# A change to a kernel

A Trainium2 kernel in raw Bass. Each change is traced through the code before it is run; then its result is given, and at the end why.

## The inputs

From the reference program:

~~~python
kernel_name = 'mk_seq_preln_d1_jaxref_r8_15c86d'
~~~

The reference program's inputs, by name, type and shape:

~~~text
L0_attn_x: float32 [32, 256, 128]
L0_attn_W_hg: float32 [384, 128]
L0_attn_b_hg: float32 [384]
L0_attn_W_out: float32 [128, 192]
L0_attn_b_out: float32 [128]
L0_attn_h0: float32 [192]
L0_ffn_ln1_g: float32 [128]
L0_ffn_ln1_b: float32 [128]
L0_ffn_ln2_g: float32 [128]
L0_ffn_ln2_b: float32 [128]
L0_ffn_Wq: float32 [128, 128]
L0_ffn_Wk: float32 [128, 128]
L0_ffn_Wv: float32 [128, 128]
L0_ffn_Wo: float32 [128, 128]
L0_ffn_Wg: float32 [128, 8]
L0_ffn_W1: float32 [8, 128, 512]
L0_ffn_b1: float32 [8, 512]
L0_ffn_W2: float32 [8, 512, 128]
L0_ffn_b2: float32 [8, 128]
~~~

## The kernel

This version passes the check below. Parts that the changes do not touch are left out, as marked.

~~~python
from contextlib import ExitStack
import numpy as np
import concourse.bass as bass
from concourse import mybir
ALU = mybir.AluOpType
ACT = mybir.ActivationFunctionType
AX = mybir.AxisListType
F32 = mybir.dt.float32
F16 = mybir.dt.float16
I32 = mybir.dt.int32
U32 = mybir.dt.uint32
P = 128
D = 128
NB, SL = 32, 256
T = NB * SL
NT = T // P
NG = NT // 4
NO = NT // 8
# ... lines 19 to 22 left out
H, DH = 16, 8
NE, F = 8, 512
FC = F // P
BS = 256
# ... lines 27 to 29 left out
OCT0 = [q // 4 for q in SEQ0]
BLK0 = [0]
for q0, q1 in zip(SEQ0, SEQ0[1:]):
    BLK0.append(BLK0[-1] + -(-(2 * (q1 - q0) * SL // BS + NE - 1) // 4) * 4)
NBLK = BLK0[-1]
HN, HBLK = TILE0[1], BLK0[1]
# ... lines 36 to 38 left out
C_ID = 0
# ... lines 40 to 42 left out
def constants():
# ... lines 44 to 47 left out
    blocks = np.arange(NBLK, dtype=np.float32)[None]
    edge = np.zeros((4, 4, 2, SL), np.float16)
    edge[:, :, 1, :] = MUL
    return c, edge.reshape(4, -1), blocks
def layer_kernel(nc, x, w_hg, b_hg, w_out, b_out, h0, g1, be1, g2, be2, wq, wk, wv, wo, wg, w1, b1,
# ... lines 53 to 59 stand in the diff
    with ctx:
        def sb(name, shape, dt=F32):
            return ctx.enter_context(nc.sbuf_tensor(name, shape, dt))
        def sem(name):
            return ctx.enter_context(nc.semaphore(name))
        bank = [ctx.enter_context(nc.psum_tensor(f"bank{k}", [P, 512], F32)) for k in range(8)]
        cst = sb("cst", [P, C_END])
        ident = cst[:, C_ID:C_ID + P]
        blkn = sb("blkn", [1, NBLK])
        ones = sb("ones", [P, P])
        X = sb("X", [P, NT, D])
        HT = sb("HT", [P, T])
# ... lines 72 to 77 stand in the diff
        ssum, sdif, sm2, sq = (sb(n, [P, 8]) for n in ("ssum", "sdif", "sm2", "sq"))
        mean = [sb(f"mean{s}", [P, 8]) for s in range(2)]
        vv, rr, nmr = ([sb(f"{n}{s}", [P, 2, 8]) for s in range(2)] for n in ("vv", "rr", "nmr"))
        mhalf = sb("mhalf", [P, 2, 8])
        xh = [sb(f"xh{s}", [P, 8, D]) for s in range(2)]
        whg = sb("whg", [P, 2, 2 * DI], F16)
        bhg = sb("bhg", [P, 2, NCH])
        bh2 = sb("bh2", [P, 2, NCH])
        wout = sb("wout", [P, NCH, D])
        bo16 = sb("bo16", [P, 2, D], F16)
        h0s = sb("h0s", [P, NCH])
# ... lines 89 to 94 stand in the diff
        wos = sb("wos", [P, D])
        wgs = sb("wgs", [P, NE])
        b1s = sb("b1s", [P, NE * FC])
        b2s = sb("b2s", [P, NE, D])
        wst = [sb(f"wst{s}", [P, F]) for s in range(2)]
        w1h, w1l, w2h, w2l = (sb(n, [P, NE, F], F16) for n in ("w1h", "w1l", "w2h", "w2l"))
        QK = [sb(f"QK{s}", [P, 4, 2, SL], F16) for s in range(4)]
        VA = [sb(f"VA{s}", [P, 16, 64]) for s in range(2)]
        arena = sb("arena", [P, 6976])
        at = [0]
        def view(n, dt=F32):
            words = n if dt == F32 else n // 2
            v = arena[:, at[0]:at[0] + words]
            at[0] += words
            assert at[0] <= 6976
            return v if dt == F32 else v.bitcast(dt)
# ... lines 111 to 114 left out
        w3_in = zflat[:, 6528:6528 + 3 * D].rearrange("p (a d) -> p a d", a=3)
        bo32 = zflat[:, 6912:6912 + D]
        bo_hi = zflat[:, 7040:7040 + D // 2].bitcast(F16)
        ot = [view(NCH * 512).rearrange("p (c t) -> p c t", c=NCH) for _ in range(2)]
        zero = view(512)
        at[0] = 0
        hl = [view(2 * 4 * SL, F16).rearrange("p (b c t) -> p b c t", b=2, c=4) for _ in range(2)]
        htg = [view(2 * 512, F16).rearrange("p (c t) -> p c t", c=2) for _ in range(2)]
        at[0] = 0
        PT = [view(512) for _ in range(8)]
        CT = view(512).rearrange("p (a t) -> p a t", a=2)
        nmax = [view(2 * H).rearrange("p (t h) -> p t h", t=2) for _ in range(2)]
        nmt = [view(SL, F16)[0:H, :] for _ in range(2)]
        rden = view(2 * H).rearrange("p (t h) -> p t h", t=2)
        CN = view(2 * D).rearrange("p (t d) -> p t d", t=2)
        CNT = view(SL)
        at[0] = 0
        MT = [view(2 * 512) for _ in range(2)]
        at[0] = 2048
        by_pair = [view(HN * NE) for _ in range(9)]
        by_token = [view(HN) for _ in range(9)]
        w_2, dif = by_token[5:7]
        tot, off, nblk, endb, cnti = (view(NE) for _ in range(5))
        blkc = view(HBLK * NE)[0:1, :].rearrange("p (b e) -> p b e", e=NE)
        blkf = sb("blkf", [1, HBLK])
        blke = sb("blke", [1, NBLK], I32)
        cntn = sb("cntn", [P, NE], I32)
# ... lines 142 to 151 stand in the diff
        YB = [view(2 * D).rearrange("p (h d) -> p h d", h=2) for _ in range(2)]
        at[0] = 0
        gat = [Z, MH]
        ob = [view(4 * D).rearrange("p (n d) -> p n d", n=4) for _ in range(2)]
        cmb = view(4 * D).rearrange("p (n d) -> p n d", n=4)
# ... lines 157 to 161 left out
        more_in = sem("more_in")
        x_in = [sem(f"x_in{k}") for k in range(NO)]
# ... lines 164 to 166 left out
        rows_clear = sem("rows_clear")
# ... lines 168 to 216 left out
        st_done = sem("st_done")
# ... lines 218 to 225 left out
        x3_ready = sem("x3_ready")
        wst_in = [sem(f"wst_in{k}") for k in range(2)]
# ... lines 228 to 235 left out
        mh_ready = sem("mh_ready")
# ... lines 237 to 241 left out
        exp6 = sem("exp6")
        idx_ready = sem("idx_ready")
        tab_ready = sem("tab_ready")
        route_done = sem("route_done")
# ... lines 246 to 253 stand in the diff
        down_done = sem("down_done")
        yb_ready = sem("yb_ready")
        yb_out = [sem(f"yb_out{k}") for k in range(2)]
        gat_in = [sem(f"gat_in{k}") for k in range(1 + GRP0[2] - GRP0[1])]
# ... lines 258 to 264 stand in the diff
        LEAD = 26
        def flat(ap):
            return ap.rearrange("p a d -> p (a d)")
        def tiles(buf, i):
            return buf[:, 4 * i:4 * i + 4, :]
        def octet(buf, j):
            return buf[:, 8 * j:8 * j + 8, :]
        def used(eng, sem_, n):
            if not isinstance(n, int) or n >= 1:
                eng.wait_ge(sem_, n)
        def blocks(eng, first, body, second_part=None):
            for b in range(first, 4):
                body(b, b % 4)
            cut = HBLK // 4 - 2
            for r0, r1 in ((1, cut), (cut, NBLK // 4 - 2)) if second_part else ((1, NBLK // 4 - 2),):
                if second_part and r0 == cut:
                    second_part()
                with eng.Fori(r0, r1) as r:
                    for q in range(4):
                        body(4 * r + q, q)
            for b in range(NBLK - 8, NBLK):
                body(b, b % 4)
        def exists(b):
            return not isinstance(b, int) or 0 <= b < NBLK
        block = ctx.enter_context(nc.Block())
        @block.sync
        def _(sp):
            def load_x(j):
                sp.dma_start(octet(X, j), x_tok[:, 8 * j:8 * j + 8, :]).then_inc(x_in[j], 16)
            def par(dst, src):
                sp.dma_start(dst, src, allow_slow_non_contiguous=True).then_inc(params_in, 16)
            def per_channel(h, col, src):
                for c, lo, hi, u, at_ in ((0, 0, 64, 0, 0), (1, 64, 96, 0, 0), (1, 0, 32, 1, 32), (2, 32, 96, 1, 0)):
                    par(col[64 * h + at_:64 * h + at_ + hi - lo, :, c:c + 1], src[lo:hi, u::2])
            def more(dst, src):
                sp.dma_start(dst, src).then_inc(more_in, 16)
            load_x(0)
            sp.dma_start(cst[:, :], const).then_inc(const_in, 16)
            load_x(1)
            sp.dma_start(whg_in, w_hg).then_inc(hg_in, 16)
            load_x(2)
            load_x(3)
            for k, src in enumerate((wq, wk, wv)):
                sp.dma_start(w3_in[:, k, :], src).then_inc(qkv_in, 16)
            load_x(4)
            load_x(5)
            sp.wait_ge(preset, 2)
            for r in range(4):
                sp.dma_start(bo32[32 * r:32 * r + 1, :], b_out).then_inc(bout_in, 16)
# ... lines 314 to 319 left out
            for k, src in enumerate((g1, be1, g2, be2)):
                par(aff[:, k:k + 1], src)
# ... lines 322 to 324 left out
            more(b1s[:, :], b1)
            more(b2s[:, :, :], b2.rearrange("(a e) d -> a e d", a=1).broadcast_to([P, NE, D]))
            sp.wait_ge(x_in[NO - 1], 16)
            sp.wait_ge(zero_ready, 1)
# ... lines 329 to 335 stand in the diff
            for i in range(NG):
                sp.wait_ge(hi_ready, i + 1)
                sp.wait_ge(lo_ready, i + 1)
                sp.dma_start(hl_dram[2 * i:2 * i + 2].rearrange("b p c t -> p b (c t)"),
                             hl[i % 2].rearrange("p b c t -> p b (c t)")).then_inc(hl_out[i % 2], 16)
            def load_qk(n):
                k = n // 2
                sp.wait_ge(hl_out[k % 2], 16 * (k // 2 + 1))
                if n >= 4:
                    sp.wait_ge(st_done, 16 * (n - 4) + 16)
                else:
                    sp.wait_ge(edge_in, 64)
                for r, (q, k) in enumerate(((0, 2), (1, 2), (0, 3))):
                    sp.dma_start(QK[n % 4][r::4, :, :, :], hl_dram[n, :, q:k + 1:k - q, :]
                                 .rearrange("(m g) c t -> m g c t", g=4)).then_inc(qk_in[n % 4], 16)
            def load_max(n):
                sp.wait_ge(nmt_ready, n + 1)
                sp.dma_start(QK[n % 4][31::32, :, 0, :], nmt[n % 2])\
# ... lines 354 to 356 left out
            def load_weight(k):
                if k >= 2:
                    sp.wait_ge(wsplit, 2 * (k - 1))
                e = k % NE
                if k < NE:
                    sp.dma_start(wst[k % 2][:, :], w1[e]).then_inc(wst_in[k % 2], 16)
                else:
                    sp.dma_start(wst[k % 2][:, :].rearrange("p (c f) -> p c f", c=FC),
                                 w2[e].rearrange("(c f) d -> f c d", f=P)).then_inc(wst_in[k % 2], 16)
# ... lines 366 to 374 left out
            def store_block(b, s):
                sp.wait_ge(yb_ready, b + 1)
                sp.dma_start(ys[bass.ds(b * BS, BS), :].rearrange("(h p) d -> p h d", p=P), YB[s])\
                  .then_inc(yb_out[s], 16)
            blocks(sp, 0, lambda b, q: store_block(b, q % 2))
            for i in range(NG):
                sp.wait_ge(comb, i + 1)
                sp.dma_start(out_tok[:, 4 * i:4 * i + 4, :], ob[i % 2]).then_inc(o_out[i % 2], 16)
            for s in range(2):
                sp.wait_ge(o_out[s], 16 * NG // 2)
        @block.gpsimd
        def _(pool):
# ... lines 387 to 398 left out
            def normed1(j):
# ... lines 400 to 402 left out
                for t in range(4, 8):
                    last = scaled(xh[j % 2][:, t, :], X[:, 8 * j + t, :], j, 0, t)
                last.then_inc(xh1p, 1)
            nc.gpsimd.memset(bo32, 0.0).then_inc(preset, 1)
            nc.gpsimd.memset(zero, 0.0).then_inc(zero_ready, 1)
# ... lines 408 to 411 left out
            for j in range(NO):
                if j + 1 < NO:
# ... lines 414 to 418 left out
                if j == 3:
                    pool.wait_ge(whg_ready, 1)
                    nc.gpsimd.tensor_tensor(whg[:, 1, :], whg_in, whg[:, 0, :], ALU.subtract).then_inc(whg_ready, 1)
                if j == 4:
# ... lines 423 to 425 left out
                    for h in range(2):
# ... lines 427 to 429 left out
                        nc.gpsimd.tensor_tensor(bo16[64 * h + 32:64 * h + 33, 0, :], bo32[64 * h + 32:64 * h + 33, :],
                                                bo_hi[64 * h + 32:64 * h + 33, :], ALU.subtract).then_inc(bout_ready, 1)
                        pool.wait_ge(bout_ready, 2 * h + 2)
                if j == 5:
                    pool.wait_ge(qkv_in, 48)
                    for a in range(2):
                        for gp in range(2):
                            nc.gpsimd.tensor_copy(
                                w3[:, a, :].rearrange("p (j d g) -> p g j d", d=DH, g=4)[:, 2 * gp:2 * gp + 2, :, :],
# ... lines 439 to 444 stand in the diff
            for s in range(2):
                nc.gpsimd.memset(VA[s][:, :, :], 0.0).then_inc(pool_own, 1)
            pool.wait_ge(b3_done, 1)
            nc.gpsimd.tensor_scalar(w3[:, :, :], w3[:, :, :], aff[:, 0:1], 1.0, ALU.mult, ALU.mult)\
# ... lines 449 to 455 left out
            nc.gpsimd.tensor_tensor(w3l[:, :, :], w3[:, :, :], w3h[:, :, :], ALU.subtract).then_inc(w3_ready, 1)
# ... lines 457 to 461 left out
            def normed3(i):
# ... lines 463 to 466 left out
                for t in range(4):
                    k = 4 * (i % 2) + t
                    last = scaled(xh[j % 2][:, k, :], X[:, 4 * i + t, :], j, 1, k)
# ... lines 470 to 473 left out
            for j in range(NO):
                normed3(2 * j)
                normed3(2 * j + 1)
                if j + 1 < NO:
                    power3(j + 1)
            def expand(b):
# ... lines 480 to 482 left out
                src = V32[:, 2 * b:2 * b + 2, :].rearrange("p k (h e d) -> p (k h) e d", e=2, d=DH)
                dst = VA[b % 2][:, :, :].rearrange("p a c -> p (a c)")
                for gg in range(2):
                    last = nc.gpsimd.tensor_copy(
                        VA[b % 2][:, :, 48 * gg:48 * gg + DH], src[:, :, gg, :])
                    last.then_inc(va_ready, 1)
            def split_weight(k):
# ... lines 490 to 495 stand in the diff
            pool.wait_ge(rows_clear, 16 * (NBLK * BS // 512))
            expand(0)
            expand(1)
            for b in range(2, SEQ0[1]):
                expand(b)
                split_weight(b - 2)
            for k in range(SEQ0[1] - 2, 2 * NE):
                split_weight(k)
            def power5(j):
# ... lines 505 to 518 stand in the diff
            pool.wait_ge(mh_ready, OCT0[1])
            pool.wait_ge(idx_ready, 1)
            for b in range(SEQ0[1], NB):
# ... lines 522 to 534 stand in the diff
            pool.wait_ge(scattered[1], 32 * (NT - HN))
            for part in range(2):
                for s in range(2):
                    pool.wait_ge(yb_out[s], 8 * BLK0[part + 1])
# ... lines 539 to 544 stand in the diff
        @block.scalar
        def _(act):
            def copy(dst, src):
                return nc.scalar.activation(dst, src, ACT.Copy)
            def normed1(j):
# ... lines 550 to 552 left out
                for t in range(4):
                    last = nc.scalar.activation(xh[j % 2][:, t, :], X[:, 8 * j + t, :], ACT.Identity,
                                                bias=nmr[j % 2][:, 0, t:t + 1], scale=rr[j % 2][:, 0, t:t + 1])
                last.then_inc(xh1a, 1)
            def hi1(j):
                act.wait_ge(tp1, j + 1)
                for h in range(2):
                    last = copy(HTS[:, 0, 1024 * j + 512 * h:1024 * j + 512 * h + 512], bank[4 + 2 * (j % 2) + h][:, :])
                last.then_inc(xt_hi, 1)
            for j in range(NO):
# ... lines 563 to 565 left out
            hi1(NO - 1)
            act.wait_ge(b3_done, 1)
            copy(bqkv[:, :], bank[3][:, 0:3]).then_inc(b3_ready, 1)
            act.wait_ge(bias_ready, 1)
            nc.scalar.activation(h0g[:, :], h0s[:, :], ACT.Sigmoid).then_inc(h0_sig, 1)
            def gates(u):
# ... lines 572 to 576 left out
                nc.scalar.activation(sh[s], H_, ACT.Sigmoid, bias=bhg[:, 0, c:c + 1]).then_inc(sig_h, 1)
                act.wait_ge(hg_done, 2 * u + 2)
                nc.scalar.activation(zg[s], G_, ACT.Sigmoid, bias=bhg[:, 1, c:c + 1])
                nc.scalar.activation(ag[s], G_, ACT.Sigmoid, bias=bh2[:, 1, c:c + 1], scale=-1.0).then_inc(sig_g, 1)
            for u in range(NCH * NO):
                gates(u)
            def zed(i):
                j = i // 2
                act.wait_ge(nmr3, j + 1)
                for t in range(3):
                    k = 4 * (i % 2) + t
                    last = nc.scalar.activation(Z[:, 4 * i + t, :], X[:, 4 * i + t, :], ACT.Identity,
                                                bias=nmr[j % 2][:, 0, k:k + 1], scale=rr[j % 2][:, 0, k:k + 1])
                last.then_inc(z_act, 1)
            def hi3(i):
# ... lines 592 to 594 left out
                copy(htg[i % 2][:, 0, :], bank[6 + i % 2][:, :]).then_inc(ht_hi, 1)
# ... lines 596 to 613 left out
            def exp_step(t):
                act.wait_ge(st_done, t + 1)
# ... lines 616 to 619 left out
            def max_evac(n):
# ... lines 621 to 623 left out
                nc.scalar.activation(nmt[n % 2], bank[7][0:H, 0:SL], ACT.Copy, scale=1.0 / MUL)\
                    .then_inc(nmt_ready, 1)
            def ctx_evac(b):
# ... lines 627 to 629 left out
                copy(CT, bank[4 + b % 2][:, :].rearrange("p (a t) -> p a t", a=2)).then_inc(ct_ready, 1)
            def cnt_evac(b):
                act.wait_ge(cnt_done, b + 1)
                nc.scalar.activation(CNT, bank[6][:, 0:SL], ACT.Identity, bias=bqkv[:, 2:3]).then_inc(cnt_ready, 1)
            def attention(first, last):
                max_evac(first)
                for b in range(first, last + 1):
                    for c in range(16):
                        if b < last:
                            exp_step(16 * b + c)
                        if b > first and c == 3:
# ... lines 641 to 643 left out
                        if b > first and c == 10:
                            cnt_evac(b - 1)
            def normed5(j):
# ... lines 647 to 649 left out
                for t in range(4):
                    last = nc.scalar.activation(xh[j % 2][:, t, :], Z[:, 8 * j + t, :], ACT.Identity,
                                                bias=nmr[j % 2][:, 0, t:t + 1], scale=rr[j % 2][:, 0, t:t + 1])
                last.then_inc(xh5a, 1)
            def evac5(j):
                act.wait_ge(tp5, j + 1)
                if j >= 2:
                    act.wait_ge(lg_done, j - 1)
                for h in range(2):
                    last = nc.scalar.activation(MT[j % 2][:, 512 * h:512 * h + 512], bank[4 + 2 * (j % 2) + h][:, :],
                                                ACT.Identity, bias=aff[:, 3:4], scale=aff[:, 2:3])
                last.then_inc(mt_ready, 1)
# ... lines 662 to 668 stand in the diff
                attention(SEQ0[part], SEQ0[part + 1])
                for j in range(OCT0[part], OCT0[part + 1]):
                    normed5(j)
                    if j > OCT0[part]:
                        evac5(j - 1)
                    rows5(j)
                evac5(OCT0[part + 1] - 1)
                act.wait_ge(dif_ready, part + 1)
                n = TILE0[part + 1] - TILE0[part]
                nc.scalar.activation(w_2[:, 0:n], dif[:, 0:n], ACT.Exp).then_inc(exp6, 1)
            act.wait_ge(tab_ready, 2)
# ... lines 680 to 693 stand in the diff
                used(act, gl_ready, b - 1)
                for c in range(FC):
                    last = nc.scalar.activation(G32[s][:, BS * c:BS * c + BS],
                                                bank[2 + 2 * s + c // 2][:, BS * (c % 2):BS * (c % 2) + BS],
                                                ACT.Gelu_apprx_tanh, bias=b1s[:, bass.ds(e * FC + c, 1)])
# ... lines 699 to 705 stand in the diff
            for q in range(4):
                load_block(q, q)
            blocks(act, -3, experts, second_part=lambda: act.wait_ge(scattered[1], 32 * (NT - HN)))
        @block.vector
        def _(dve):
# ... lines 711 to 722 left out
            def moments(j, done, second=False):
                s = j % 2
                V.tensor_tensor(ssum[:, :], mom[:, :, 1], mom[:, :, 4], ALU.add)
                V.tensor_tensor(sdif[:, :], mom[:, :, 1], mom[:, :, 4], ALU.subtract)
                own(V.tensor_tensor(sm2[:, :], mom[:, :, 2], mom[:, :, 5], ALU.add))
                settled()
                V.tensor_scalar(mean[s][:, :], ssum[:, :], 0.5, None, ALU.mult)
                own(V.scalar_tensor_tensor(sq[:, :], sdif[:, :], D / 4.0, sdif[:, :], ALU.mult, ALU.mult))
                settled()
                own(V.tensor_tensor(sq[:, :], sm2[:, :], sq[:, :], ALU.add))
                settled()
                if second:
                    V.tensor_scalar(vv[s][:, 1, :], sq[:, :], (1.0 + EPS) / D, EPS * EPS, ALU.mult, ALU.add)
                V.tensor_scalar(vv[s][:, 0, :], sq[:, :], 1.0 / D, EPS, ALU.mult, ALU.add).then_inc(done, 1)
            def offsets(j, rs, done, n=1):
                s = j % 2
                dve.wait_ge(rs, j + 1)
                for r in range(n):
                    last = V.scalar_tensor_tensor(nmr[s][:, r, :], mean[s][:, :], -1.0, rr[s][:, r, :],
                                                  ALU.mult, ALU.mult)
# ... lines 743 to 755 left out
            for j in range(NO):
# ... lines 757 to 761 left out
                if j == NO - 1:
                    dve.wait_ge(params_in, 16 * NPAR)
                    V.tensor_scalar(bh2[:, 0, :], bhg[:, 0, :], 0.5, None, ALU.add)
                    V.tensor_scalar(bh2[:, 1, :], bhg[:, 1, :], -1.0, None, ALU.mult).then_inc(bias_ready, 1)
# ... lines 766 to 775 left out
            def product(u):
# ... lines 777 to 779 left out
                V.tensor_tensor(zg[s], zg[s], gv[s], ALU.mult).then_inc(v_ready, 1)
            def scans(u):
# ... lines 782 to 785 left out
                for b in range(2):
                    t = slice(SL * b, SL * b + SL)
                    V.tensor_tensor_scan(ot[j % 2][:, c, t], ag[s][:, t], zg[s][:, t], h0g[:, c:c + 1],
                                         ALU.mult, ALU.add).then_inc(scan_done, 1)
            def add_y(j):
                dve.wait_ge(y_done, j + 1)
                for h in range(2):
                    x = tiles(X, 2 * j + h)
                    V.tensor_tensor(x, bank[4 + 2 * (j % 2) + h][:, :].rearrange("p (n d) -> p n d", d=D),
                                    x, ALU.add).then_inc(x1_ready, 1)
# ... lines 796 to 803 left out
            add_y(NO - 1)
            def lo3(i):
                dve.wait_ge(ht_hi, i + 1)
                V.scalar_tensor_tensor(htg[i % 2][:, 1, :], htg[i % 2][:, 0, :], -1.0, bank[6 + i % 2][:, :],
                                       ALU.mult, ALU.add).then_inc(ht_lo, 1)
            def parts3(i):
                s = i % 2
                dve.wait_ge(hi_ready, i + 1)
                for c in range(2):
                    last = V.scalar_tensor_tensor(hl[s][:, :, 2 * c + 1, :],
                                                  bank[3 * s + c][:, :].rearrange("p (b t) -> p b t", b=2),
                                                  bqkv[:, c:c + 1], hl[s][:, :, 2 * c, :], ALU.add, ALU.subtract)
# ... lines 816 to 821 left out
            for j in range(NO):
# ... lines 823 to 827 left out
                if j + 1 < NO:
# ... lines 829 to 837 left out
            def max_chunk(u):
                n, g, j = u // 16, u // 4 % 4, u % 4
                dve.wait_ge(s_done, u + 1)
                if u % 16 == 0 and n >= 2:
                    dve.wait_ge(nmt_done, n - 1)
# ... lines 843 to 848 stand in the diff
                V.reciprocal(rden, src[:, :, :, DH]).then_inc(den_ready, 1)
                dve.wait_ge(den_ready, b + 1)
                if b:
                    dve.wait_ge(cnt_done, b)
                V.tensor_tensor(CN.rearrange("p t (h d) -> p t h d", d=DH), src[:, :, :, 0:DH],
                                rden[:, :, :, None].broadcast_to([P, 2, H, DH]), ALU.mult).then_inc(cn_ready, 1)
            def ctx_add(b):
                dve.wait_ge(wo_done, b + 1)
                z2 = Z[:, 2 * b:2 * b + 2, :]
                V.tensor_tensor(z2, bank[7][:, 0:2 * D].rearrange("p (n d) -> p n d", d=D), z2, ALU.add)\
                    .then_inc(x3_ready, 1)
            def attention(first, last):
                for u in range(16 * first, 16 * first + LEAD):
                    max_chunk(u)
                for b in range(first, last + 1):
# ... lines 864 to 869 stand in the diff
                            ctx_add(b - 1)
            def moments5(j):
                dve.wait_ge(x3_ready, 4 * j + 4)
                stats(j, Z)
                moments(j, norm5)
            def normed5(j):
                s = j % 2
                offsets(j, rs5, nmr5)
                if j >= 2:
                    dve.wait_ge(tp5, j - 1)
                    dve.wait_ge(mh_ready, j - 1)
                for t in range(4, 8):
                    last = V.tensor_scalar(xh[s][:, t, :], Z[:, 8 * j + t, :], mean[s][:, t:t + 1],
                                           rr[s][:, 0, t:t + 1], ALU.subtract, ALU.mult)
# ... lines 884 to 891 left out
            def route(part):
                nt, nb = TILE0[part + 1] - TILE0[part], BLK0[part + 1] - BLK0[part]
                lg, key, oh1, oh2, l2, ohs, cum, dst, prd = (v[:, 0:nt * NE] for v in by_pair)
# ... lines 895 to 900 left out
                dve.wait_ge(lg_done, OCT0[part + 1])
                dve.wait_ge(ones_ready, 1)
                dve.wait_ge(more_in, 48)
                step(V.tensor_copy(lg, bank[0][:, NE * TILE0[part]:NE * TILE0[part + 1]]))
                for src, oh, m, r in ((lg, oh1, m1, r1), (l2, oh2, m2, r2)):
                    step(V.tensor_reduce(m, by_tile(src), AX.X, ALU.max))
                    step(V.tensor_tensor(by_tile(key), by_tile(src), over_e(m), ALU.is_equal))
                    step(V.tensor_tensor(by_tile(key), by_tile(key), keys, ALU.mult))
                    step(V.tensor_reduce(r, by_tile(key), AX.X, ALU.max))
                    step(V.tensor_tensor(by_tile(oh), by_tile(key), over_e(r), ALU.is_equal))
                    if src is lg:
                        step(V.scalar_tensor_tensor(l2, oh1, -BIG, lg, ALU.mult, ALU.add))
                V.tensor_tensor(dif, m2, m1, ALU.subtract).then_inc(dif_ready, 1)
                step(V.tensor_tensor(by_expert(ohs).rearrange("p e n -> p n e"), by_tile(oh1), by_tile(oh2), ALU.add))
                V.tensor_reduce(tot, by_expert(ohs), AX.X, ALU.add).then_inc(tot_ready, 1)
                step(V.tensor_tensor_scan(cum, ones[:, 0:1].broadcast_to([P, NE * nt]), ohs, 0.0, ALU.mult, ALU.add))
                step(V.tensor_tensor(cum, cum, ohs, ALU.subtract))
                dve.wait_ge(cnt_sum, part + 1)
                step(V.tensor_scalar(cntn[:, :], bank[1][:, 0:NE], float(BS - 1), None, ALU.add))
                step(V.tensor_scalar(cntn[:, :], cntn[:, :], BS.bit_length() - 1, None, ALU.logical_shift_right))
                step(V.tensor_copy(nblk, cntn[:, :]))
                step(V.tensor_tensor_scan(endb, ones[:, 0:NE], nblk, float(BLK0[part]), ALU.mult, ALU.add))
                step(V.tensor_tensor(off, endb, nblk, ALU.subtract))
                step(V.scalar_tensor_tensor(off, off, float(BS), bank[2][:, 0:NE], ALU.mult, ALU.add))
                step(V.tensor_tensor(off, off, by_expert(cum)[:, :, 0], ALU.subtract))
                step(V.tensor_tensor(by_expert(dst), by_expert(cum), off[:, :, None].broadcast_to([P, NE, nt]), ALU.add))
                for q, (oh, df) in enumerate(((oh1, d1f), (oh2, d2f))):
                    step(V.tensor_tensor(by_tile(prd), by_tile(oh), by_expert(dst).rearrange("p e n -> p n e"), ALU.mult))
                    step(V.tensor_reduce(df, by_tile(prd), AX.X, ALU.add))
# ... lines 930 to 933 left out
                step(V.tensor_reduce(blkf[:, 0:nb], blkc[:, 0:nb, :], AX.X, ALU.add))
                V.tensor_scalar(blke[:, of_blocks], blkf[:, 0:nb], float(NE - 1), None, ALU.min).then_inc(tab_ready, 1)
                dve.wait_ge(exp6, part + 1)
                step(V.tensor_scalar(w_1, w_2, 1.0, None, ALU.add))
                step(V.reciprocal(wts[:, 0, of_tiles], w_1))
                V.tensor_tensor(wts[:, 1, of_tiles], w_2, wts[:, 0, of_tiles], ALU.mult).then_inc(route_done, 1)
                for done in (idx_ready, tab_ready, route_done):
                    dve.wait_ge(done, part + 1)
            for part in range(2):
                first, last = SEQ0[part], SEQ0[part + 1] - 1
                attention(SEQ0[part], SEQ0[part + 1])
                moments5(OCT0[part])
                for j in range(OCT0[part], OCT0[part + 1]):
                    if j + 1 < OCT0[part + 1]:
# ... lines 948 to 960 stand in the diff
                V.tensor_copy(GH[s], G32[s]).then_inc(gh_own, 1)
                dve.wait_ge(gh_own, b + 1)
                V.tensor_tensor(GL[s], G32[s], GH[s], ALU.subtract).then_inc(gl_ready, 1)
            def y_out(b, s):
                e = dve.value_load(blke[0:1, bass.ds(b, 1)], min_val=0, max_val=NE - 1)
                dve.wait_ge(down_done, b + 1)
                used(dve, yb_out[s], 8 * (b - s))
# ... lines 968 to 980 stand in the diff
                if i < GRP0[1]:
                    dve.wait_ge(gat_in[0], 32 * HN)
                else:
                    dve.wait_ge(gat_in[1 + i - GRP0[1]], 32 * 4)
                used(dve, comb, i)
                for t in range(4):
                    n = 4 * i + t
                    last = V.scalar_tensor_tensor(cmb[:, t, :], gat[0][:, n, :], wts[:, 0, n:n + 1],
                                                  X[:, n, :], ALU.mult, ALU.add)
# ... lines 990 to 993 left out
                for t in range(4):
                    n = 4 * i + t
                    last = V.scalar_tensor_tensor(ob[i % 2][:, t, :], gat[1][:, n, :], wts[:, 1, n:n + 1],
                                                  cmb[:, t, :], ALU.mult, ALU.add)
                last.then_inc(comb, 1)
        @block.tensor
        def _(pe):
            def mm(dst, lhsT, rhs, start=True, stop=True):
                return nc.tensor.matmul(dst, lhsT, rhs, start=start, stop=stop)
            def transposes(bk, src, t0):
                for t in range(4):
                    last = nc.tensor.transpose(bk[:, P * t:P * t + P], src[:, t0 + t, :], ident)
                return last
            pe.wait_ge(const_in, 16)
            for j in range(NO):
# ... lines 1009 to 1011 left out
                transposes(bank[4 + 2 * (j % 2)], xh[j % 2], 0)
                pe.wait_ge(xh1p, j + 1)
                transposes(bank[5 + 2 * (j % 2)], xh[j % 2], 4).then_inc(tp1, 1)
            pe.wait_ge(w3_perm, 5)
            pe.wait_ge(params_in, 16 * NPAR)
            for c in range(3):
                last = mm(bank[3][:, c:c + 1], w3[:, c, :], aff[:, 1:2])
# ... lines 1019 to 1039 left out
            def y_step(j):
# ... lines 1041 to 1043 left out
                for t in range(4):
                    d = slice(P * t, P * t + P)
                    for c in range(-1, NCH):
                        for h in range(2):
                            r = slice(HK * h, HK * h + HK)
                            dst = bank[4 + 2 * (j % 2) + h][:, d]
# ... lines 1050 to 1059 left out
            def tp3_step(i):
# ... lines 1061 to 1063 left out
                transposes(bank[6 + i % 2], xh[i // 2 % 2], 4 * (i % 2)).then_inc(tp3, 1)
# ... lines 1065 to 1106 left out
            def scores(t, u, st, sc):
# ... lines 1108 to 1116 left out
                if st:
                    a.then_inc(st_done, 1)
                if sc:
                    b.then_inc(s_done, 1)
            def pv(G):
# ... lines 1122 to 1128 left out
                for kt in range(2):
                    for j in range(4):
                        c = 64 * (8 * kt + 4 * gp + j) + 32 * gg
                        last = mm(bank[4 + b % 2][32 * j:32 * j + 32, SL * gp:SL * gp + SL],
# ... lines 1133 to 1136 left out
            def max_t(n):
                pe.wait_ge(max_done, 16 * n + 16)
                if n > 0:
                    pe.wait_ge(nmt_ready, n)
                    pe.wait_ge(x3_ready, max(n - 2, 0))
# ... lines 1142 to 1147 stand in the diff
                    pe.wait_ge(cnt_ready, b)
                for qt in range(2):
                    for gp in range(2):
                        last = nc.tensor.transpose(bank[6][:, SL * qt + P * gp:SL * qt + P * gp + P],
                                                   CT[:, gp, P * qt:P * qt + P], ident)
                last.then_inc(ctt_done, 1)
            def ctx_n(b):
                pe.wait_ge(cn_ready, b + 1)
                for qt in range(2):
                    last = nc.tensor.transpose(bank[6][:, P * qt:P * qt + P], CN[:, qt, :], ident)
                last.then_inc(cnt_done, 1)
            def ctx_o(b, more):
# ... lines 1160 to 1162 left out
                for qt in range(2):
                    last = mm(bank[7][:, P * qt:P * qt + P], CNT[:, P * qt:P * qt + P], wos[:, :])
                last.then_inc(wo_done, 1)
            def attention(first, last):
                t0, t1 = 16 * first, 16 * last
                for u in range(t0, t0 + LEAD):
                    scores(0, u, False, True)
                    if u == t0 + 17:
                        max_t(first)
                if first == 0:
                    pe.wait_ge(lo_ready, NG)
                    pe.wait_ge(v3_ready, NG)
                for t in range(t0, t1 + 16):
                    b, c = t // 16, t % 16
                    if t < t1:
                        scores(t, t + LEAD, True, t + LEAD < t1)
                    if c % 4 == 2 and t0 + 6 <= t < t1 + 6:
# ... lines 1180 to 1186 stand in the diff
                    if b > first and c == 12:
                        ctx_o(b - 1, b + 1 < last)
            def tp5_step(j):
                if j >= 2:
                    pe.wait_ge(mt_ready, j - 1)
                pe.wait_ge(xh5a, j + 1)
                transposes(bank[4 + 2 * (j % 2)], xh[j % 2], 0)
                pe.wait_ge(xh5d, j + 1)
                transposes(bank[5 + 2 * (j % 2)], xh[j % 2], 4).then_inc(tp5, 1)
            def logits(j):
                pe.wait_ge(mt_ready, j + 1)
                for t in range(8):
                    last = mm(bank[0][:, NE * (8 * j + t):NE * (8 * j + t) + NE], MT[j % 2][:, P * t:P * t + P], wgs[:, :])
                last.then_inc(lg_done, 1)
            for part in range(2):
# ... lines 1202 to 1206 left out
                pe.wait_ge(x3_ready, SEQ0[part + 1])
                for j in range(OCT0[part], OCT0[part + 1]):
                    tp5_step(j)
                    if j > OCT0[part]:
                        logits(j - 1)
                logits(OCT0[part + 1] - 1)
                pe.wait_ge(tot_ready, part + 1)
                mm(bank[1][:, 0:NE], ones[:, 0:P], tot)
# ... lines 1215 to 1225 stand in the diff
            def part(w, e, c):
# ... lines 1227 to 1239 stand in the diff
                pe.wait_ge(gl_ready, b + 1)
                used(pe, yb_ready, b - 1)
                for h in range(2):
                    dst = bank[6 + s][:, P * h:P * h + P]
                    for c in range(FC):
                        x = slice(BS * c + P * h, BS * c + P * h + P)
                        mm(dst, GH[s][:, x], part(w2h, e, c), start=c == 0, stop=False)
                        mm(dst, GH[s][:, x], part(w2l, e, c), start=False, stop=False)
                        last = mm(dst, GL[s][:, x], part(w2h, e, c), start=False, stop=c == FC - 1)
                last.then_inc(down_done, 1)
            def experts(b, q):
                if exists(b + 3):
                    block_t(b + 3, (q + 3) % 4)
                if exists(b + 2):
                    up(b + 2, q % 2)
                if exists(b):
                    down(b, q % 2)
            blocks(pe, -3, experts)
def kernel(**inputs):
# ... lines 1259 to 1262 left out
    arrays = {
# ... lines 1264 to 1267 left out
        "b_out": a["L0_attn_b_out"].reshape(1, D),
        "h0": a["L0_attn_h0"].reshape(2, HC).T,
        "g1": a["L0_ffn_ln1_g"].reshape(D, 1),
        "be1": a["L0_ffn_ln1_b"].reshape(D, 1),
        "g2": a["L0_ffn_ln2_g"].reshape(D, 1),
        "be2": a["L0_ffn_ln2_b"].reshape(D, 1),
# ... lines 1274 to 1279 left out
        "b1": a["L0_ffn_b1"].reshape(NE, FC, P).transpose(2, 0, 1).reshape(P, NE * FC),
# ... lines 1281 to 1293 left out
~~~

## The check

Each version is built for the chip and then run in the instruction-level simulator with its race detector on. The run must end, and the outputs must be finite and agree with the reference within bounds. A version can fail by a data race, a semaphore race, a deadlock, NaN or inf, wrong values, a read of memory that it has not written, or a refusal by the build. The simulator fills memory that was never written with NaN and refuses most reads of bytes that still belong to an earlier tile.

## Change 1, to the kernel above

~~~diff
--- before.py
+++ after.py
@@ -53,7 +53,7 @@
                  w2, b2, const, const_sel, const_blk, out):
     x_tok = x.rearrange("b (m p) d -> p (b m) d", p=P)
     out_tok = out.rearrange("b (m p) d -> p (b m) d", p=P)
-    xs = nc.dram_tensor("expert_in", (NBLK * BS, D), F32, kind="Internal").ap()
+    xs = nc.dram_tensor("expert_in", (NBLK * BS, 2 * D), F16, kind="Internal").ap()
     ys = nc.dram_tensor("expert_out", (NBLK * BS, D), F32, kind="Internal").ap()
     hl_dram = nc.dram_tensor("qk_parts", (NB, P, 4, SL), F16, kind="Internal").ap()
     ctx = ExitStack()
@@ -72,6 +72,7 @@
         HTS = HT[:, :].bitcast(F16).rearrange("p (c t) -> p c t", c=2)
         MH = HT[:, :].rearrange("p (n d) -> p n d", d=D)
         V32 = MH
+        MHL = HT[:, :].bitcast(F16).rearrange("p (n d) -> p n d", d=2 * D)
         Z = sb("Z", [P, NT, D])
         zflat = Z[:, :, :].rearrange("p n d -> p (n d)")
         mom = sb("mom", [P, 8, 6])
@@ -89,6 +90,7 @@
         h0g = sb("h0g", [P, NCH])
         ones16 = sb("ones16", [P, P], F16)
         bqkv = sb("bqkv", [P, 3])
+        id16 = sb("id16", [P, P], F16)
         aff = sb("aff", [P, 4])
         w3 = sb("w3", [P, 3, D])
         w3h, w3l = (sb(n, [P, 3, D], F16) for n in ("w3h", "w3l"))
@@ -142,10 +144,8 @@
         idx = sb("idx", [P, 2, NT], U32)
         wts = sb("wts", [P, 2, NT])
         at[0] = 0
-        XB = [view(2 * D).rearrange("p (h d) -> p h d", h=2) for _ in range(4)]
-        xm = view(BS)
-        xmh = [view(BS, F16) for _ in range(2)]
-        xml = [view(BS, F16) for _ in range(2)]
+        XB = [view(2 * 2 * D, F16).rearrange("p (h d) -> p h d", h=2) for _ in range(4)]
+        XT = [view(2 * BS, F16).rearrange("p (c t) -> p c t", c=2) for _ in range(2)]
         G32 = [view(FC * BS) for _ in range(2)]
         GH = [view(FC * BS, F16) for _ in range(2)]
         GL = [view(FC * BS, F16) for _ in range(2)]
@@ -246,8 +246,12 @@
         scattered = [sem(f"scattered{k}") for k in range(2)]
         xb_in = [sem(f"xb_in{k}") for k in range(4)]
         tp7 = sem("tp7")
-        xmh_ready = sem("xmh_ready")
-        xml_ready = sem("xml_ready")
+        x7_ready = sem("x7_ready")
+        hi5_ready = sem("hi5_ready")
+        b1_done = sem("b1_done")
+        b1_added = sem("b1_added")
+        w1_own = sem("w1_own")
+        id_ready = sem("id_ready")
         up_done = sem("up_done")
         gelu_done = sem("gelu_done")
         gl_ready = sem("gl_ready")
@@ -258,7 +262,6 @@
         comb = sem("comb")
         o_out = [sem(f"o_out{k}") for k in range(2)]
         den_ready = sem("den_ready")
-        xm_own = sem("xm_own")
         gh_own = sem("gh_own")
         cmb_own = sem("cmb_own")
         NPAR = 24
@@ -329,7 +332,7 @@
             rows = NBLK * BS // P
             xz = xs.rearrange("(p r) d -> p (r d)", r=rows)
             for k in range(rows * D // 512):
-                sp.dma_start(xz[:, 512 * k:512 * k + 512], zero).then_inc(rows_clear, 16)
+                sp.dma_start(xz[:, 1024 * k:1024 * k + 1024], zero.bitcast(F16)).then_inc(rows_clear, 16)
             sp.wait_ge(qk_zero, 4)
             for s in range(4):
                 sp.dma_start(QK[s][31::32, :, :, :].rearrange("j g c t -> j (g c t)"), const_sel).then_inc(edge_in, 16)
@@ -439,6 +442,7 @@
                                 w3_in[:, a, 64 * gp:64 * gp + 64].rearrange("p (j g d) -> p g j d", g=2, d=DH))\
                                 .then_inc(w3_perm, 1)
                     nc.gpsimd.tensor_copy(w3[:, 2, :], w3_in[:, 2, :]).then_inc(w3_perm, 1)
+            nc.gpsimd.tensor_copy(id16[:, :], ident).then_inc(id_ready, 1)
             for s in range(4):
                 nc.gpsimd.memset(QK[s][:, :, :, :].rearrange("p g c t -> p (g c t)"), 0.0).then_inc(qk_zero, 1)
             nc.gpsimd.memset(ones[:, :], 1.0).then_inc(ones_ready, 1)
@@ -490,6 +494,10 @@
                 whi, wlo = (w1h, w1l) if k < NE else (w2h, w2l)
                 e, src = k % NE, wst[k % 2][:, :]
                 pool.wait_ge(wst_in[k % 2], 16 * (k // 2 + 1))
+                if k < NE:
+                    pool.wait_ge(b1_done, k + 1)
+                    nc.gpsimd.tensor_scalar(src, src, aff[:, 2:3], 1.0, ALU.mult, ALU.mult).then_inc(w1_own, 1)
+                    pool.wait_ge(w1_own, k + 1)
                 nc.gpsimd.tensor_copy(whi[:, e, :], src).then_inc(wsplit, 1)
                 pool.wait_ge(wsplit, 2 * k + 1)
                 nc.gpsimd.tensor_tensor(wlo[:, e, :], src, whi[:, e, :], ALU.subtract).then_inc(wsplit, 1)
@@ -505,14 +513,21 @@
                 if j >= 2:
                     pool.wait_ge(xh5a, j - 1)
                 power(j, norm5, rs5, 1)
-            def norm5_step(j):
+            def lo5(j):
+                pool.wait_ge(hi5_ready, j + 1)
+                nc.gpsimd.tensor_tensor(octet(MHL, j)[:, :, D:2 * D], xh[j % 2][:, :, :], octet(MHL, j)[:, :, 0:D],
+                                        ALU.subtract).then_inc(mh_ready, 1)
+            def norm5_step(j, first):
                 power5(j)
+                if j > first:
+                    lo5(j - 1)
                 nc.gpsimd.tensor_tensor(octet(X, j), octet(X, j), octet(Z, j), ALU.add).then_inc(base_ready, 1)
             def scatter(n, k):
                 pool.indirect_dma_start(xs, bass.IndirectOffsetOnAxis(idx[:, k, n:n + 1], 0),
-                                        MH[:, n, :], None).then_inc(scattered[n // HN], 16)
+                                        MHL[:, n, :], None).then_inc(scattered[n // HN], 16)
             for j in range(OCT0[1]):
-                norm5_step(j)
+                norm5_step(j, 0)
+            lo5(OCT0[1] - 1)
             pool.wait_ge(lg_done, OCT0[1])
             expand(SEQ0[1])
             expand(SEQ0[1] + 1)
@@ -522,13 +537,18 @@
                 if b >= SEQ0[1] + 2:
                     expand(b)
                 for q in range(4):
+                    pool.wait_ge(st_done, 16 * b + 4 * q + 1)
                     scatter(2 * (b - SEQ0[1]) + q // 2, q % 2)
             for j in range(OCT0[1], NO):
-                norm5_step(j)
+                norm5_step(j, OCT0[1])
+            lo5(NO - 1)
             pool.wait_ge(mh_ready, NO)
             pool.wait_ge(idx_ready, 2)
             for n in range(HN, NT):
                 for k in range(2):
+                    ahead = 2 * (n - HN) + k - 8
+                    if ahead >= 0:
+                        pool.wait_ge(down_done, ahead * (HBLK - 10) // (2 * (NT - HN) - 8) + 1)
                     scatter(n, k)
             pool.wait_ge(base_ready, NO)
             pool.wait_ge(scattered[0], 32 * HN)
@@ -539,6 +559,8 @@
                 for n in range(TILE0[part], TILE0[part + 1]):
                     done = gat_in[1 + (n - HN) // 4 if part else 0]
                     for k in range(2):
+                        if part == 0:
+                            pool.wait_ge(down_done, HBLK + (2 * n + k) * (HBLK - 2) // (2 * HN) + 1)
                         pool.indirect_dma_start(gat[k][:, n, :], None, ys[0:BS * BLK0[part + 1], :],
                                                 bass.IndirectOffsetOnAxis(idx[:, k, n:n + 1], 0))\
                             .then_inc(done, 16)
@@ -662,7 +684,7 @@
             def rows5(j):
                 act.wait_ge(xh5a, j + 1)
                 act.wait_ge(xh5d, j + 1)
-                copy(octet(MH, j), xh[j % 2][:, :, :]).then_inc(mh_ready, 1)
+                copy(octet(MHL, j)[:, :, 0:D], xh[j % 2][:, :, :]).then_inc(hi5_ready, 1)
             for part in range(2):
                 if part:
                     act.wait_ge(route_done, 1)
@@ -680,14 +702,13 @@
             def load_block(b, q):
                 act.dma_start(XB[q], xs[bass.ds(b * BS, BS), :].rearrange("(h p) d -> p h d", p=P))\
                   .then_inc(xb_in[q], 16)
-            def x_hi(b, q):
+            def x_evac(b, q):
                 s = q % 2
                 act.wait_ge(tp7, b + 1)
                 if exists(b + 4):
                     load_block(b + 4, q)
                 used(act, up_done, b - 1)
-                nc.scalar.activation(xmh[s], bank[s][:, 0:BS], ACT.Identity,
-                                     bias=aff[:, 3:4], scale=aff[:, 2:3]).then_inc(xmh_ready, 1)
+                copy(XT[s].rearrange("p c t -> p (c t)"), bank[s][:, 0:BS].bitcast(F16)).then_inc(x7_ready, 1)
             def gelu(b, s):
                 e = act.value_load(blke[0:1, bass.ds(b, 1)], min_val=0, max_val=NE - 1)
                 act.wait_ge(up_done, b + 1)
@@ -699,7 +720,7 @@
                 last.then_inc(gelu_done, 1)
             def experts(b, q):
                 if exists(b + 3):
-                    x_hi(b + 3, (q + 3) % 4)
+                    x_evac(b + 3, (q + 3) % 4)
                 if exists(b + 2):
                     gelu(b + 2, q % 2)
             act.wait_ge(scattered[0], 32 * HN)
@@ -843,6 +864,11 @@
                 V.tensor_reduce(nmax[n % 2][:, :, 4 * j + g],
                                 bank[u % 2][:, :].rearrange("p (q t) -> p q t", q=2),
                                 AX.X, ALU.max, negate=True).then_inc(max_done, 1)
+            def b1_add(k):
+                dve.wait_ge(b1_done, k + 1)
+                dve.wait_ge(more_in, 48)
+                V.tensor_tensor(b1s[:, FC * k:FC * k + FC], b1s[:, FC * k:FC * k + FC],
+                                bank[7][:, 256 + FC * k:256 + FC * k + FC], ALU.add).then_inc(b1_added, 1)
             def ctx_norm(b):
                 dve.wait_ge(ctt_done, b + 1)
                 src = bank[6][:, :].rearrange("p (t h r) -> p t h r", t=2, r=16)
@@ -864,6 +890,8 @@
                     for c in range(16):
                         if 16 * b + c + LEAD < 16 * last:
                             max_chunk(16 * b + c + LEAD)
+                        if c == 4 and 2 <= b < 2 + NE:
+                            b1_add(b - 2)
                         if b > first and c == 6:
                             ctx_norm(b - 1)
                         if b > first and c == 13:
@@ -948,13 +976,6 @@
                         moments5(j + 1)
                     normed5(j)
                 route(part)
-            def x_lo(b, s):
-                dve.wait_ge(xmh_ready, b + 1)
-                used(dve, xml_ready, b)
-                V.tensor_scalar(xm, bank[s][:, 0:BS], aff[:, 2:3], aff[:, 3:4], ALU.mult, ALU.add)\
-                    .then_inc(xm_own, 1)
-                dve.wait_ge(xm_own, b + 1)
-                V.tensor_tensor(xml[s], xm, xmh[s], ALU.subtract).then_inc(xml_ready, 1)
             def split(b, s):
                 dve.wait_ge(gelu_done, b + 1)
                 used(dve, down_done, b - 1)
@@ -968,13 +989,11 @@
                 V.tensor_tensor(YB[s], bank[6 + s][:, 0:2 * D].rearrange("p (h d) -> p h d", d=D),
                                 b2s[:, bass.ds(e, 1), :].broadcast_to([P, 2, D]), ALU.add).then_inc(yb_ready, 1)
             def experts(b, q):
-                if exists(b + 3):
-                    x_lo(b + 3, (q + 1) % 2)
                 if exists(b + 1):
                     split(b + 1, (q + 1) % 2)
                 if exists(b - 1):
                     y_out(b - 1, (q + 1) % 2)
-            blocks(dve, -3, experts)
+            blocks(dve, -1, experts)
             y_out(NBLK - 1, 1)
             dve.wait_ge(base_ready, NO)
             for i in range(NG):
@@ -1142,6 +1161,13 @@
                 for qt in range(2):
                     last = mm(bank[7][0:H, P * qt:P * qt + P], nmax[n % 2][:, qt, :], ident)
                 last.then_inc(nmt_done, 1)
+            def b1_shift(k):
+                pe.wait_ge(wst_in[k % 2], 16 * (k // 2 + 1))
+                pe.wait_ge(x3_ready, k + 1)
+                for c in range(FC):
+                    last = mm(bank[7][:, 256 + FC * k + c:256 + FC * k + c + 1], wst[k % 2][:, P * c:P * c + P],
+                              aff[:, 3:4])
+                last.then_inc(b1_done, 1)
             def ctx_t(b):
                 pe.wait_ge(ct_ready, b + 1)
                 if b:
@@ -1180,7 +1206,11 @@
                         pv((t - 6) // 4)
                     if b > first and c == 5:
                         ctx_t(b - 1)
+                    if c == 3 and 2 <= b < 2 + NE:
+                        b1_shift(b - 2)
                     if b + 1 < last and c == 7:
+                        if 2 <= b < 2 + NE:
+                            pe.wait_ge(b1_added, b - 1)
                         max_t(b + 1)
                     if b > first and c == 9:
                         ctx_n(b - 1)
@@ -1215,11 +1245,15 @@
                 mm(bank[2][:, 0:NE], cst[:, C_TRI:C_TRI + P], tot).then_inc(cnt_sum, 1)
             pe.wait_ge(tab_ready, 2)
             pe.wait_ge(wsplit, 4 * NE)
+            pe.wait_ge(id_ready, 1)
             def block_t(b, q):
                 pe.wait_ge(xb_in[q], 4 * (b - q) + 16)
-                used(pe, xml_ready, b - 1)
-                for h in range(2):
-                    last = nc.tensor.transpose(bank[q % 2][:, P * h:P * h + P], XB[q][:, h, :], ident)
+                used(pe, x7_ready, b - 1)
+                dst = bank[q % 2][:, 0:BS].bitcast(F16)
+                for c in range(2):
+                    for h in range(2):
+                        last = nc.tensor.transpose(dst[:, BS * c + P * h:BS * c + P * h + P],
+                                                   XB[q][:, h, P * c:P * c + P], id16[:, :])
                 last.then_inc(tp7, 1)
             def expert_of(b):
                 return pe.value_load(blke[0:1, bass.ds(b, 1)], min_val=0, max_val=NE - 1)
@@ -1227,13 +1261,13 @@
                 return w[:, bass.ds(e, 1), P * c:P * c + P].rearrange("p a f -> p (a f)")
             def up(b, s):
                 e = expert_of(b)
-                pe.wait_ge(xml_ready, b + 1)
+                pe.wait_ge(x7_ready, b + 1)
                 used(pe, gelu_done, b - 1)
                 for c in range(FC):
                     dst = bank[2 + 2 * s + c // 2][:, BS * (c % 2):BS * (c % 2) + BS]
-                    mm(dst, part(w1h, e, c), xmh[s], stop=False)
-                    mm(dst, part(w1h, e, c), xml[s], start=False, stop=False)
-                    last = mm(dst, part(w1l, e, c), xmh[s], start=False)
+                    mm(dst, part(w1h, e, c), XT[s][:, 0, :], stop=False)
+                    mm(dst, part(w1h, e, c), XT[s][:, 1, :], start=False, stop=False)
+                    last = mm(dst, part(w1l, e, c), XT[s][:, 0, :], start=False)
                 last.then_inc(up_done, 1)
             def down(b, s):
                 e = expert_of(b)
~~~

### Trace

1. Hunks in order.
- xs becomes fp16 rows of 2*D; MHL is a second fp16 view of HT; id16 [P,P] fp16 is added.
- XB becomes fp16; XT replaces xm, xmh and xml.
- Semaphores: x7_ready, hi5_ready, b1_done, b1_added, w1_own and id_ready come; xmh_ready, xml_ready and xm_own go.
- The zero fill goes through fp16; Pool fills id16.
- split_weight scales wst by aff[:,2:3] in place.
- lo5 is new on Pool; scatters and gathers gain waits on st_done and down_done.
- ACT rows5 writes the high half; x_evac replaces x_hi.
- DVE gains b1_add, loses x_lo, and its block loop starts at -1.
- PE gains b1_shift (bank 7, columns 256 up); block_t does four fp16 transposes; up reads XT.

2. Sizes. The scatters of part 0 cover 2*(NB-SEQ0[1]) tiles and must reach `32 * HN`, so with two tiles per sequence SEQ0[1] is NB/2. Code for j == 5 gives NB at least 24; OCT0 needs SEQ0[1] divisible by 4. The case NB=32 gives SEQ0[1]=16, HN=32, HBLK=40, NBLK=80; NB=24 gives 12, 24, 32, 64.

3. Zero fill. Each partition has rows*256 fp16 values; rows*128/512 trips of 1024 cover exactly that. The trips are NBLK/2, and Pool waits for 16*(NBLK*256/512), the same number. `zero.bitcast(F16)` is 1024 wide.

4. Views. MHL tile n is 256 fp16, or 512 bytes, the bytes of MH tile n, so the aliasing with V32 is as MH had it: octets of part 0 cover tiles 0..31, while the later expands read tiles 32 and up. In the arena XB takes 0..1024 words, XT 1024..1536, G32 up to 3584, GH up to 4608, GL up to 5632, YB up to 6144, below 6976. G32 now begins at 1536, over MT and by_pair. ACT writes it only after `tab_ready, 2`, by which point the logits and the by_pair reads are over. w_2 lies near word 4512, under GH, which DVE itself writes later. cmb now lies over XT, but DVE combines after y_out of the last block, which follows the last down and so the last up.

5. id16 reads cst on Pool. Is const_in ordered before it? Pool's waits in the normalisation loop are left out. The xh double buffer needs a tp1 order there, and PE waits `const_in, 16` before its first transpose, but the exact line is not printed. PE waits `id_ready, 1` before using id16. id16 costs 256 bytes per partition; the total cannot be formed because C_END, DI and NCH are left out, although the printed part is large.

6. b1_shift(k) at step b=k+2, c=3. `wst_in[k % 2], 16 * (k // 2 + 1)` covers its weights, and aff was waited for earlier through params_in. Could bank 7 be in use by another engine? The last PE writer was ctx_o(b-2) at step b-1, c=12. `x3_ready, k + 1` is b-1, so ctx_add(b-2) has finished its DVE read. ACT's max_evac(b) must precede nmt_ready b+1, which feeds load_max(b), needed by the scores of batch b at c=0. Each of the four matmuls starts its own column; the Trainium skill's PSUM page says a first matmul clears the written bits of the bank, not the data, so the earlier columns stay. No sum is open in the bank.

7. The DVE read of bank 7: b1_add at c=4 waits `b1_done, k + 1`. PE's next write there is max_t(b+1) at c=7, and it now waits `b1_added, b - 1`, which is k+1. For b 2..9 the guard b+1 < last holds with last at least 12, so each step runs once and no case falls into the overlap step of two parts. PE at c=4..6 writes banks 0, 1, 4 to 6 and the stores of scores, not bank 7.

8. Could this chain deadlock? At c=4 DVE first needs s_done for u=16b+30, issued by PE at c=4, after b1_shift. From DVE in this step, PE at c=7 needs only max chunks of c=5 or earlier and b1_add. Pool's split_weight(k) waits b1_done k+1, reached in step k+2; expand(k+3) follows, needed only in step k+3. load_weight(k) waits for split k-2, whose b1_shift ran at step k, c=3, and PE needs that weight at step k+2. Where SP issues load_weight among its other loads is left out; nothing printed contradicts the order.

9. The weight itself: Pool scales src after b1_done, so PE saw unscaled w1 for the product with be2. `w1_own, k + 1` orders scale and split. wsplit still rises 2 per weight, reaching 32 for PE. b1s is loaded by `more_in, 48` before the add, and ACT's gelu reads it after tab_ready 2. The algebra (xh*g2+be2)W1 is kept; the bias column order FC*k+c matches b1s.

10. lo5(j) reads xh and the high half after `hi5_ready, j + 1`. May ACT's normed5(j+2) overwrite xh tiles 0..3 first? Its waits are left out, and mh_ready is now Pool's. Pool runs lo5(j) before power5(j+2), whose completion raises rs5; DVE offsets waits rs5 and gives nmr5 and the nmr that ACT scales with. The GPSIMD page warns that cores run on separately, yet each core handles its own partitions in order, and power5's completion takes all eight. DVE's half has `mh_ready, j - 1`. The reverse wait, rows5(j-1) before normed5(j) on ACT, leaves no cycle.

11. Pacing waits. The st_done limit is 16*31+13=509 of 512; the expand for sequence b comes before its scatters' waits, so pv of b is fed. Part 1 scatters: ahead up to 55, 55*30//56+1=30. ACT stops for scattered[1] before body 32, after gelu(33), so down(29) can finish. With NB=24 the bound is 22 and gelu reaches 25. Gathers: 40+63*38//64+1=78 of 80.

12. block_t. Four fp16 transposes fill 512 fp16, 1 KiB of one bank; runs are 128 long and even, which fits the two-at-a-time writes of small elements. Output dtype equals input dtype. tp7 lets ACT read and reload XB; x7_ready b-1 frees the bank, up_done b-1 frees XT, x7_ready b+1 feeds up. The removed DVE read of the bank leaves ACT its only reader. Layout: c=0 high, c=1 low, tokens 128h+t, as up uses.

13. DVE from -1: trip -1 does split(0,0), trip 0 split(1,1), trip 1 adds y_out(0,0). Earlier trips held only x_lo.

14. No printed line breaks an order or a value. The riskiest new access is the write to bank 7 between the attention steps, closed by `x3_ready, k + 1` and `b1_added, b - 1`. What remains open is space and SP's placement of weight loads, both unseen. The forecast is a pass.

Verdict before the run: it passes the check (chance of passing: 82 in 100).

### Result

The version passed the check. It also gave the right result on a Trainium2 chip.

## Why change 1 passed

A near version deadlocked:

~~~text
DeadlockException: Deadlock detected!
simulate(): machine quiescent with 5 timeline(s) still parked — deadlock:
  Core 0: ACT waits for PL, PL waits for PE, PE waits for ACT.
  The program has branches, so an instruction said to be still to come may never run.
  Core 0: ACT is stuck at I-4830 (RegisterMove, just after kernel.py:715): scattered1 (Sem205) is 896 and must be >= 1024. PL I-1548 (DMACopy, kernel.py:526) would add 16, but comes 1 instruction after I-1547, where PL is stuck; 7 more instructions would add to it.
[cut]
~~~

From that version to this one:

~~~diff
--- before.py
+++ after.py
@@ -547,5 +547,7 @@
             for n in range(HN, NT):
                 for k in range(2):
-                    pool.wait_ge(down_done, (2 * (n - HN) + k) * (HBLK - 2) // (2 * (NT - HN)) + 1)
+                    ahead = 2 * (n - HN) + k - 8
+                    if ahead >= 0:
+                        pool.wait_ge(down_done, ahead * (HBLK - 10) // (2 * (NT - HN) - 8) + 1)
                     scatter(n, k)
             pool.wait_ge(base_ready, NO)
~~~

The easiest place to break it was the ring between Pool's paced scatters, PE and ACT. ACT stops before body 32 at `act.wait_ge(scattered[1], 32 * (NT - HN))`, having run `gelu(33)` and `x_evac(34)`. The message's 1024 gives NT - HN = 32, so HBLK = 40 and the cut is at r = 8.

While ACT stands there, PE finishes body 32 and `down(32)`, so down_done can reach 33. In body 33 `up(35)` waits for x7_ready 36, which `x_evac(35)` would give in ACT's body 32.

The near version paced with `(2 * (n - HN) + k) * (HBLK - 2) // (2 * (NT - HN)) + 1`. At index 55 this is 33, but at index 56 it is 34. So 56 scatters ran and the 57th was stuck: scattered1 is 56 * 16 = 896, and that one plus the 7 more complete 1024. This matches the message exactly. PE's line is cut; its wait was likely the x7_ready one.

In this version `ahead * (HBLK - 10) // (2 * (NT - HN) - 8) + 1` ends at 55 * 30 // 56 + 1 = 30, below 33, and the first eight scatters do not wait. The rule comes from the code: a wait on PE's progress that stands before scatters ACT waits for must not exceed what PE can do while ACT waits for Pool.

The trace in hindsight. The forecast was right. Step 11 decided it: 30 is the highest down_done asked for by the scatters, and ACT has run gelu(33) before it stops. It did not work out PE's real limit of 33, set by `up(35)`, so the margin of three was not stated, and step 14 named bank 7 as riskiest instead. Steps 5, 8 and 10 rested partly on left-out lines: the early const_in order, the place of load_weight among SP's loads, and ACT's waits in normed5. The pass settles the open doubts of space and of SP's placement for this run, and the message confirms step 2's case of 32 tiles in the second part.

To carry over. When a DMA issuer is paced by another engine's progress, compute the largest count it asks for and compare it with the count reachable while a third engine still waits for those same DMAs, including the lookahead stages that come first in the blocked engine's loop body.
